# A change to a kernel

A Trainium2 kernel in raw Bass. Each change is traced through the code before it is run; then its result is given, and at the end why.

## The inputs

From the reference program:

~~~python
kernel_name = 'mk_flamingo_gated_d1_seqx_r4_0554d2'
~~~

The reference program's inputs, by name, type and shape:

~~~text
x: float32 [8, 256, 256]
ctx_768: float32 [8, 120, 192]
g_xattn: float32 [1]
g_ffn: float32 [1]
L0_xattn_Wq: float32 [256, 512]
L0_xattn_Wk: float32 [192, 512]
L0_xattn_Wv: float32 [192, 512]
L0_xattn_Wout: float32 [512, 256]
L0_xattn_bout: float32 [256]
L0_ffn_gate_w: float32 [256, 8]
L0_ffn_w_gate: float32 [8, 256, 512]
L0_ffn_w_up: float32 [8, 256, 512]
L0_ffn_w_down: float32 [8, 512, 256]
L0_ffn_ws_gate: float32 [256, 512]
L0_ffn_ws_up: float32 [256, 512]
L0_ffn_ws_down: float32 [512, 256]
~~~

## The kernel

This version passes the check below. Parts that the changes do not touch are left out, as marked.

~~~python
from contextlib import ExitStack
import concourse.bass as bass
from concourse import mybir
F32 = mybir.dt.float32
F32R = mybir.dt.float32r
U32 = mybir.dt.uint32
I32 = mybir.dt.int32
ALU = mybir.AluOpType
ACT = mybir.ActivationFunctionType
AX = mybir.AxisListType
P = 128
HEADS = 8
DH = 64
PAIRS = HEADS // 2
EPS = 1e-5
HI, LO = 0, 1
PASSES = ((HI, HI), (HI, LO), (LO, HI))
def build(nc, x, ctx_in, g_xattn, g_ffn, wq, wk, wv, wo, bout, gate_w, w_gate, w_up, w_down,
          ws_gate, ws_up, ws_down, out):
    B, S, H = x.shape
    _, M, C = ctx_in.shape
    INNER = HEADS * DH
    KT = H // P
    CT = 2
    CP = C // CT
    QT = S // P
    MT = INNER // P
    T = B * QT
    SCALE = DH ** -0.5
    N = B * S
    E, _, D = w_gate.shape
    KD = D // P
    TOP = 2
    R = QT * P
    SHARED = N // R
    ROUTED = N * TOP // R + E - 1
    TILES = SHARED + ROUTED
    SLOT_STEPS = 2 + 2 * 4
    LAST_PAIR = TILES // 2 * 2 - 2
    CUTS = SHARED - 2
    RW = H + 2
    IDC, WC = H, H + 1
    GW = 2 * KT * D
    RAW = GW + KD * H
    EARLY = 7
    xg = nc.dram_tensor("xg", (ROUTED * R, RW), F32, kind="Internal").ap()
    es = ExitStack()
    early = ExitStack()
    with es:
        def sb(name, shape, dt=F32):
            return es.enter_context(nc.sbuf_tensor(name, shape, dt))
        def sb_attn(name, shape, dt=F32):
            return early.enter_context(nc.sbuf_tensor(name, shape, dt))
        def sem(name):
            return es.enter_context(nc.semaphore(name))
        psum = es.enter_context(nc.psum_tensor("psum", [P, 8, 512], F32))
        SCORES = [psum[:, 0:2], psum[:, 2:4]]
        TURNED = [psum[:, 6:8], psum[:, 4:6]]
        BA0, BA1, BB0, BB1, BC0, BC1, BD, BE = (psum[:, n] for n in range(8))
        GATE, UP = [psum[:, 0], psum[:, 2]], [psum[:, 1], psum[:, 3]]
        YB, TXB = [psum[:, 4, 0:H], psum[:, 5, 0:H]], psum[:, 6]
# ... lines 62 to 64 left out
        tg = sb("tg", [P, 2])
        xr = [sb(f"xr{k}", [P, T, RW]) for k in range(TOP)]
# ... lines 67 to 76 left out
        before = sb("before", [P, P])
# ... lines 78 to 82 left out
        etab = sb("etab", [1, ROUTED + 2], I32)
        pos = sb("pos", [P, TOP, T], U32)
        pad = sb("pad", [P, QT, RW])
        wstage = sb_attn("wstage", [P, 4, 1024])
# ... lines 87 to 107 left out
        pT = sb_attn("pT", [M, 2, HEADS, S], F32R)
        oT = sb_attn("oT", [P, 2, PAIRS, S], F32R)
        rows = sb_attn("rows", [P, T, H])
        early.close()
        wgu = [sb(f"wgu{h}", [P, 2, 2 * KT, D // 2], F32R) for h in range(2)]
        wdn = [sb(f"wdn{h}", [P, 2, KD // 2, H], F32R) for h in range(2)]
        xin = sb("xin", [P, 2, QT, RW])
        tx = [sb(f"tx{n}", [P, 2, KT, R], F32R) for n in range(2)]
        meta = sb("meta", [P, 2, QT, 2])
        hid = sb("hid", [P, 2, 2 * R])
        hs = [sb(f"hs{h}", [P, 2, KD // 2, R], F32R) for h in range(2)]
        ys = sb("ys", [P, 2, QT, H])
        small = [sb_attn(f"small{n}", [P, T]) for n in range(6)]
        score = sb_attn("score", [P, T, E])
        shift = sb_attn("shift", [P, T, E])
        sel = [sb_attn(f"sel{k}", [P, T, E]) for k in range(TOP)]
        mask = sb_attn("mask", [P, T, E])
        inside = sb_attn("inside", [P, T, E])
        total = sb_attn("total", [P, T, E])
        cum = [sb_attn(f"cum{n}", [P, T, E]) for n in range(2)]
        slot = sb_attn("slot", [P, T, E])
        picked = [sb_attn(f"picked{k}", [P, T, E]) for k in range(TOP)]
        tokens_e = sb_attn("tokens_e", [P, E])
        square = sb_attn("square", [P, E, E])
        square2 = sb_attn("square2", [P, E, E])
# ... lines 133 to 139 left out
        raw = sb("raw", [P, E + 1, RAW])
# ... lines 141 to 182 left out
        s_added = sem("s_added")
        pad_ready, id_ready = sem("pad_ready"), sem("id_ready")
        s_gw, gw_hi, gw_lo = sem("s_gw"), sem("gw_hi"), sem("gw_lo")
        stat2_step, stat2_ready, stat2_passed = sem("stat2_step"), sem("stat2_ready"), sem("stat2_passed")
        var2_passed, rstd2_step, rstd2_ready = sem("var2_passed"), sem("rstd2_step"), sem("rstd2_ready")
        xn2_ready, row0_ready, row1_ready = sem("xn2_ready"), sem("row0_ready"), sem("row1_ready")
        x2_done, x2_hi, x2_lo = sem("x2_done"), sem("x2_hi"), sem("x2_lo")
        l_done, l_ready = sem("l_done"), sem("l_ready")
        route_step = sem("route_step")
        shifted, expd = sem("shifted"), sem("expd")
        mask_ready, prefix_done = sem("mask_ready"), sem("prefix_done")
        counts_ready, slot_step = sem("counts_ready"), sem("slot_step")
        pos_ready, etab_ready = sem("pos_ready"), sem("etab_ready")
        tx_done, tx_hi, tx_lo = sem("tx_done"), sem("tx_hi"), sem("tx_lo")
        gu_done, silu_ready, h_ready = sem("gu_done"), sem("silu_ready"), sem("h_ready")
        h_hi, h_lo = sem("h_hi"), sem("h_lo")
        d_done, y_ready = sem("d_done"), sem("y_ready")
        w_hi = [sem(f"w_hi{g}") for g in range(4)]
        w_lo = [sem(f"w_lo{g}") for g in range(4)]
        meta_ready, pool_passed = sem("meta_ready"), sem("pool_passed")
        def f32(ap):
            return ap.bitcast(F32)
        def flat(ap):
            return ap.rearrange("p a b -> p (a b)")
        def group_raw(e, g):
            w = raw[:, bass.ds(e, 1)].squeeze(1)
            if g < 2:
                return w[:, 0:GW].rearrange("p (a n) -> p a n", n=D)[:, :, g * (D // 2):(g + 1) * (D // 2)]
            n = KD // 2 * H
            return w[:, GW + (g - 2) * n:GW + (g - 1) * n].rearrange("p (a n) -> p a n", n=H)
        def group_split(g, part):
            return (wgu[g] if g < 2 else wdn[g - 2])[:, part]
        def expert(eng, t):
            return eng.value_load(etab[0:1, bass.ds(t - SHARED, 1)], min_val=0, max_val=E - 1)
        def over_tiles(eng, step, routed_from_here=None):
            def peeled(t):
                step(t, t % 2, lambda d: t + d >= SHARED)
# ... lines 220 to 229 left out
        def over_routed(eng, step):
            with eng.Fori(SHARED // 2, LAST_PAIR // 2) as u:
                for p in range(2):
                    step(u * 2 + p, p, lambda d: True)
            for t in range(LAST_PAIR, TILES):
                step(t, t % 2, lambda d: True)
        def cuts(t, routed):
            return t - CUTS if routed else 1
        def has(n):
            return not isinstance(n, int) or 0 <= n < B
        def is_last(b):
            return isinstance(b, int) and b == B
        def over_batches(eng, step, before_last=None):
            step(0)
            step(1)
            with eng.Fori(2, B - 2) as b:
                step(b)
            for b in range(B - 2, B + 1):
                if b == B and before_last:
                    before_last()
                step(b)
        def exists(t):
            return not isinstance(t, int) or t < TILES
        block = es.enter_context(nc.Block())
        @block.sync
        def _(sp):
            def load_expert(sp, e):
                gate, up, down = (w_gate[e], w_up[e], w_down[e]) if e < E else (ws_gate, ws_up, ws_down)
                for n, w in enumerate((gate, up)):
                    sp.dma_start(raw[:, e, n * KT * D:(n + 1) * KT * D].rearrange("p (k d) -> p k d", d=D),
                                 w.rearrange("(k p) d -> p k d", p=P)).then_inc(s_raw[e], 16)
                sp.dma_start(raw[:, e, GW:RAW].rearrange("p (m h) -> p m h", h=H),
                             down.rearrange("(m p) h -> p m h", p=P)).then_inc(s_raw[e], 16)
            x_rows = x.rearrange("b (j p) h -> p (b j) h", p=P)
            sp.dma_start(rows[:, 0:QT], x_rows[:, 0:QT]).then_inc(s_x0, 16)
            def load_matrix(n, w, k):
                part = w.shape[0] // k
                sp.dma_start(wstage[0:part, n].rearrange("p (k n) -> p k n", k=k),
                             w.rearrange("(k p) n -> p k n", k=k)).then_inc(s_w[n], 16)
# ... lines 269 to 281 left out
            def store_rows(b):
                sp.wait_ge(y_added, b + 1)
                sp.dma_start(out[bass.ds(b * S, S)].rearrange("(j p) h -> p j h", p=P),
                             rows[:, bass.ds(b * QT, QT)]).then_inc(s_rows, 16)
            def shared_rows(t):
                sp.dma_start(xin[:, t % 2, :, 0:H], xr[0][:, t * QT:(t + 1) * QT, 0:H]).then_inc(x_loaded[t % 2], 16)
            def residual(t):
                sp.dma_start(ys[:, t % 2], out[t * R:(t + 1) * R].rearrange("(j q) h -> q j h", q=P)) \
                    .then_inc(s_res[t % 2], 16)
            def slot_rows(start, p):
                sp.dma_start(xin[:, p], xg[bass.ds(start, R)].rearrange("(j q) c -> q j c", q=P)) \
                    .then_inc(x_loaded[p], 16)
# ... lines 294 to 303 left out
            later = {0: (6, 5), 1: (4,), 2: (3,), 3: (2,), 4: (1,), 5: (0,)}
            for t in range(SHARED):
                sp.wait_ge(tx_done, t + 1)
                if t + 2 < SHARED:
                    shared_rows(t + 2)
                if t + 1 < SHARED:
                    if t >= 1:
                        sp.wait_ge(s_stored[(t + 1) % 2], 16 * ((t + 1) // 2))
                    residual(t + 1)
                for e in later.get(t, ()):
                    if e == 1:
                        sp.wait_ge(etab_ready, 1)
                    load_expert(sp, e)
                if t == SHARED - 2:
                    sp.wait_ge(s_slots, 16 * TOP * T)
                    slot_rows(0, 0)
                    sp.wait_ge(tx_done, SHARED)
                    slot_rows(R, 1)
                sp.wait_ge(y_ready, t + 1)
                sp.dma_start(out[t * R:(t + 1) * R].rearrange("(j q) h -> q j h", q=P), ys[:, t % 2]) \
                    .then_inc(s_stored[t % 2], 16)
            def refill(t, p, routed):
                if exists(t + 2):
                    start = t * R + (2 * R - N)
                    if not isinstance(t, int):
                        start = sp.snap(start)
                    sp.wait_ge(tx_done, t + 1)
                    sp.sem_inc(sp_passed, 1)
                    sp.wait_ge(meta_ready, t - (SHARED - 1))
                    slot_rows(start, p)
            over_routed(sp, refill)
            sp.wait_ge(s_added, 16 * QT * ROUTED)
        @block.gpsimd
        def _(pool):
            nc.gpsimd.memset(ident[:], 0.0).then_inc(const_ready, 1)
            nc.gpsimd.memset(half[:], -0.5).then_inc(const_ready, 1)
            pool.wait_ge(const_ready, 2)
            nc.gpsimd.affine_select(out=ident[:], in_=ident[:], compare_op=ALU.not_equal, fill=1.0,
                                    base=0, pattern=[[-1, P]], channel_multiplier=1).then_inc(ident_ready, 1)
            pool.dma_start(gx[:, 0:1], g_xattn.partition_broadcast(P)).then_inc(s_g, 16)
            pool.dma_start(gx[:, 1:2], g_ffn.partition_broadcast(P)).then_inc(s_g, 16)
            pool.dma_start(bias[:], bout.partition_broadcast(P)).then_inc(s_b, 16)
            def context(n):
                pool.wait_ge(cT_done, n)
                nc.gpsimd.tensor_copy(cbuf[:], crow[:, bass.ds(n, 1)].squeeze(1)).then_inc(ctx_ready, 1)
            def prepare(n):
                pool.wait_ge(stat_ready, n + 1)
                pool.sem_inc(var_passed, 1)
                nc.gpsimd.tensor_scalar(vare[:], mv[:, :, 1], EPS, None, ALU.add).then_inc(rstd_step, 1)
                pool.wait_ge(rstd_step, n + 1)
                nc.gpsimd.tensor_tensor(rstd[:], vare[:], half[:], ALU.pow).then_inc(rstd_ready, 1)
            def prepare2(n):
                pool.wait_ge(stat2_ready, n + 1)
                pool.sem_inc(pool_passed, 1)
                nc.gpsimd.tensor_scalar(vare2[:], mv2[:, :, 1], EPS, None, ALU.add).then_inc(rstd2_step, 1)
                pool.wait_ge(rstd2_step, n + 1)
                nc.gpsimd.tensor_tensor(rstd2[:], vare2[:], half[:], ALU.pow).then_inc(rstd2_ready, 1)
            def keep_rows(n):
                pool.wait_ge(xn2_ready, n + 1)
                nc.gpsimd.tensor_copy(xr[1][:, bass.ds(n * QT, QT), 0:H], xn2[:]).then_inc(row1_ready, 1)
            def normalise(b, j):
                pool.wait_ge(rden_ready, QT * b + j + 1)
                nc.gpsimd.tensor_tensor(prob[:, j], prob[:, j], rden[:, j].unsqueeze(2).to_broadcast([P, HEADS, M]),
                                        ALU.mult).then_inc(norm_ready, 1)
            def add_bias(b):
                pool.wait_ge(xn_ready, b + 1)
                r = rows[:, bass.ds(b * QT, QT)]
                nc.gpsimd.tensor_tensor(r, r, bias[:].unsqueeze(1).to_broadcast([P, QT, H]),
                                        ALU.add).then_inc(biased, 1)
            def step(b):
                if has(b - 2):
# ... lines 375 to 386 left out
            prepare(0)
            nc.gpsimd.memset(f32(kz[:]), 0.0).then_inc(zero_ready, 1)
            pool.wait_ge(s_c, 16)
            context(0)
            nc.gpsimd.memset(f32(vz[:]), 0.0).then_inc(zero_ready, 1)
            nc.gpsimd.memset(pad[:], 0.0).then_inc(pad_ready, 1)
            pool.wait_ge(pad_ready, 1)
            nc.gpsimd.iota(pad[:, :, IDC].bitcast(I32), pattern=[[P, QT]], base=N, channel_multiplier=1) \
                .then_inc(pad_ready, 1)
            for k in range(TOP):
                nc.gpsimd.iota(xr[k][:, :, IDC].bitcast(I32), pattern=[[P, T]], base=0, channel_multiplier=1) \
                    .then_inc(id_ready, 1)
            nc.gpsimd.memset(ones[:], 1.0).then_inc(const_ready, 1)
            for t in (more, before):
                nc.gpsimd.memset(t[:], 1.0).then_inc(const_ready, 1)
            nc.gpsimd.iota(count_i[:], pattern=[[1, ROUTED]], base=0, channel_multiplier=0).then_inc(const_ready, 1)
            pool.wait_ge(const_ready, 6)
            nc.gpsimd.affine_select(out=more[:], in_=more[:], compare_op=ALU.is_gt, fill=0.0, base=0,
                                    pattern=[[-1, E], [1, E]], channel_multiplier=0).then_inc(const_ready, 1)
            nc.gpsimd.affine_select(out=before[:], in_=before[:], compare_op=ALU.is_gt, fill=0.0, base=0,
                                    pattern=[[1, P]], channel_multiplier=-1).then_inc(const_ready, 1)
            prepare(1)
            pool.wait_ge(s_b, 16)
            pool.wait_ge(tanh_ready, 1)
            nc.gpsimd.tensor_scalar(bias[:], bias[:], tg[:, 0:1], None, ALU.mult).then_inc(bias_ready, 1)
            pool.wait_ge(bias_ready, 1)
            over_batches(pool, step)
            split_low_shared = [group_raw(E, g) for g in range(4)]
            for g in (1, 2):
                pool.wait_ge(w_hi[g], 1)
                nc.gpsimd.tensor_tensor(group_split(g, LO), split_low_shared[g], f32(group_split(g, HI)),
                                        ALU.subtract).then_inc(w_lo[g], 1)
            prepare2(B - 1)
            keep_rows(B - 1)
            slot_steps = 0
            src = total
            pool.wait_ge(counts_ready, 1)
            for n, d in enumerate((1, 2, 4, 8)):
                dst = cum[n % 2]
                nc.gpsimd.tensor_copy(dst[:, 0:d], src[:, 0:d]).then_inc(slot_step, 1)
                nc.gpsimd.tensor_tensor(dst[:, d:T], src[:, d:T], src[:, 0:T - d], ALU.add).then_inc(slot_step, 1)
                slot_steps += 2
                pool.wait_ge(slot_step, slot_steps)
                src = dst
            nc.gpsimd.tensor_tensor(slot[:], src[:], total[:], ALU.subtract).then_inc(slot_step, 1)
            pool.wait_ge(slot_step, slot_steps + 1)
            nc.gpsimd.tensor_tensor(slot[:], slot[:], inside[:], ALU.add).then_inc(slot_step, 1)
            pool.wait_ge(id_ready, TOP)
            pool.wait_ge(row0_ready, B)
            pool.wait_ge(row1_ready, B)
            pool.wait_ge(pos_ready, 1)
            pool.wait_ge(s_pad, 16 * ROUTED)
            for j in range(T):
                for k in range(TOP):
                    pool.indirect_dma_start(out=xg, out_offset=bass.IndirectOffsetOnAxis(ap=pos[:, k, j:j + 1], axis=0),
                                            in_=xr[k][:, j, :], in_offset=None).then_inc(s_slots, 16)
            def split_low(number, g, e):
                pool.wait_ge(w_hi[g], number)
                nc.gpsimd.tensor_tensor(group_split(g, LO), group_raw(e, g), f32(group_split(g, HI)),
                                        ALU.subtract).then_inc(w_lo[g], 1)
            def copy_meta(t, p):
                pool.wait_ge(x_loaded[p], (t // 2 + 1) * 16 if isinstance(t, int) else t * 8 + (16 - 8 * p))
                pool.sem_inc(pool_passed, 1)
                nc.gpsimd.tensor_copy(meta[:, p], xin[:, p, :, IDC:RW]).then_inc(meta_ready, 1)
            def tile(t, p, routed):
                if exists(t + 1):
                    e1 = expert(pool, t + 1)
                    split_low(cuts(t + 1, True), 1, e1)
                    split_low(cuts(t + 1, True), 2, e1)
                if isinstance(t, int) or routed(-1):
                    pool.wait_ge(s_added, t * (16 * QT) - 16 * QT * SHARED)
                    pool.sem_inc(pool_passed, 1)
                if exists(t + 1):
                    copy_meta(t + 1, 1 - p)
                pool.wait_ge(y_ready, t + 1)
                pool.sem_inc(pool_passed, 1)
                for j in range(QT):
                    pool.indirect_dma_start(
                        out=out, out_offset=bass.IndirectOffsetOnAxis(ap=meta[:, p, j, 0:1].bitcast(U32), axis=0),
                        in_=ys[:, p, j], in_offset=None, compute_op=ALU.add).then_inc(s_added, 16)
            pool.wait_ge(etab_ready, 1)
            for e in range(E):
# ... lines 469 to 484 left out
        def _(act):
            def matrix_high(n):
                w, part = ((wq_s, P), (wk_s, CP), (wv_s, CP), (wo_s, P))[n]
                act.wait_ge(s_w[n], 16)
                nc.scalar.copy(w[:, HI].rearrange("p k n -> p (k n)"), wstage[0:part, n]).then_inc(whi_ready, 1)
            def transposed(n):
                act.wait_ge(xT_done, n + 1)
                nc.scalar.copy(xT[:, HI].rearrange("p k s -> p (k s)"), BC1).then_inc(xT_hi, 1)
            def transposed_context(n):
                act.wait_ge(cT_done, n + 1)
                nc.scalar.copy(cT[:, HI].rearrange("p k s -> p (k s)"), BC1[0:CP, 0:CT * M]).then_inc(cT_hi, 1)
            def projected(n):
                for i, bank in enumerate((BA0, BA1)):
                    act.wait_ge(q_done, 2 * n + i + 1)
                    nc.scalar.mul(qT[:, HI, 2 * i:2 * i + 2].rearrange("p k s -> p (k s)"), bank, SCALE) \
                        .then_inc(q_hi, 1)
            def projected_keys(n):
                act.wait_ge(k_done, n + 1)
                act.wait_ge(zero_ready, 1)
                for a in range(2):
                    r = slice(a * DH, (a + 1) * DH)
                    i = nc.scalar.copy(kz[r, HI, :, a], BB0[r, 0:MT * M].rearrange("p (m k) -> p m k", k=M))
                i.then_inc(k_hi, 1)
            def exp(b, j):
                act.wait_ge(max_ready, QT * b + j + 1)
                sc = SCORES[j][:, :, 0:4 * M].rearrange("p c (h k) -> p c h k", k=M)
                for h in range(HEADS):
                    i = nc.scalar.activation(prob[:, j, h], sc[:, h // 4, h % 4], ACT.Exp, bias=mx[:, j, h:h + 1],
                                             accum_out=den[:, j, h:h + 1])
                i.then_inc(exp_ready, 1)
            def values(b):
                act.wait_ge(v_done, b + 1)
                act.wait_ge(zero_ready, 2)
                v = vz[:, HI].rearrange("p (g a) (c d) -> p g (a c) d", a=2, c=2)[:, :, 0:4:3]
                nc.scalar.copy(v, BE[0:M].rearrange("p (g a d) -> p g a d", g=PAIRS, a=2)).then_inc(v_hi, 1)
            def turned(b):
                for i in range(2):
                    act.wait_ge(p_done, 2 * b + i + 1)
                    nc.scalar.copy(pT[:, HI, 4 * i:4 * i + 4].rearrange("p (c h) s -> p c (h s)", c=2),
                                   TURNED[i][0:M]).then_inc(p_hi, 1)
            def attended(b, i):
                act.wait_ge(o_done, 2 * b + i + 1)
                nc.scalar.copy(oT[:, HI, 2 * i:2 * i + 2].rearrange("p k s -> p (k s)"), (BD, BC0)[i]).then_inc(o_hi, 1)
            def normed(n):
                act.wait_ge(xn2_ready, n + 1)
                nc.scalar.copy(xr[0][:, bass.ds(n * QT, QT), 0:H], xn2[:]).then_inc(row0_ready, 1)
                act.wait_ge(x2_done, n + 1)
                nc.scalar.copy(flat(x2T[:, HI]), BC0).then_inc(x2_hi, 1)
            def split_high(t, g, e):
                nc.scalar.copy(group_split(g, HI), group_raw(e, g)).then_inc(w_hi[g], 1)
            def rows_high(t, p):
                act.wait_ge(tx_done, t + 1)
                nc.scalar.copy(flat(tx[p][:, HI]), TXB).then_inc(tx_hi, 1)
# ... lines 538 to 560 left out
            def shared_high():
                act.wait_ge(s_raw[E], 48)
                for g in range(4):
                    split_high(0, g, E)
# ... lines 565 to 568 left out
            act.wait_ge(s_g, 32)
            nc.scalar.activation(tg[:], gx[:], ACT.Tanh).then_inc(tanh_ready, 1)
            projected(0)
            matrix_high(2)
# ... lines 573 to 577 left out
            def silu(t, h):
                act.wait_ge(gu_done, t * 2 + h + 1)
                nc.scalar.activation(hid[:, h], GATE[h], ACT.Silu).then_inc(silu_ready, 1)
            def hidden_high(t, h):
                act.wait_ge(h_ready, t * 2 + h + 1)
                nc.scalar.copy(flat(hs[h][:, HI]), hid[:, h]).then_inc(h_hi, 1)
# ... lines 584 to 588 left out
            def tile(t, p, routed):
                e1 = expert(act, t + 1) if exists(t + 1) and routed(1) else None
                e2 = expert(act, t + 2) if exists(t + 2) and routed(2) else None
                late = isinstance(t, int) and t == SHARED - 1
                if exists(t + 1) and not late:
                    rows_high(t + 1, 1 - p)
                begun = isinstance(t, int) and t == 0
                if begun:
                    act.wait_ge(shifted, 1)
                    nc.scalar.activation(score[:], shift[:], ACT.Exp).then_inc(expd, 1)
                else:
                    silu(t, 1)
                if isinstance(t, int) and t == 1:
                    act.wait_ge(prefix_done, 1)
                    nc.scalar.copy(flat(inside[:]), BE[:, 0:T * E])
                    nc.scalar.copy(flat(total[:]), BE[:, T * E:2 * T * E]).then_inc(counts_ready, 1)
                if e1 is not None:
                    split_high(t + 1, 1, e1)
                if not begun:
                    hidden_high(t, 1)
                if e1 is not None:
                    act.wait_ge(d_done, t * 2 + 1)
                    split_high(t + 1, 2, e1)
                if late:
                    rows_high(t + 1, 1 - p)
                if exists(t + 1):
                    silu(t + 1, 0)
                    if e2 is not None:
                        split_high(t + 2, 0, e2)
                    hidden_high(t + 1, 0)
                if e1 is not None:
                    act.wait_ge(d_done, t * 2 + 2)
                    split_high(t + 1, 3, e1)
            def all_weights():
                act.wait_ge(etab_ready, 1)
                for e in range(E):
                    act.wait_ge(s_raw[e], 48)
            over_tiles(act, tile, all_weights)
        @block.vector
        def _(dve):
            def low(dst, src, hi, done):
                nc.vector.tensor_tensor(dst, src, hi, ALU.subtract).then_inc(done, 1)
            def matrix_low(n):
                w, part = ((wq_s, P), (wk_s, CP), (wv_s, CP), (wo_s, P))[n]
                dve.wait_ge(whi_ready, n + 1)
                low(flat(w[:, LO]), wstage[0:part, n], flat(f32(w[:, HI])), wlo_ready)
            def statistics(n):
                for j in range(QT):
                    nc.vector.bn_stats(stats[:, j], rows[:, bass.ds(n * QT + j, 1)].squeeze(1)).then_inc(stat_step, 1)
                dve.wait_ge(stat_step, QT * n + QT)
                dve.sem_inc(stat_passed, 1)
                for j in range(QT):
                    i = nc.vector.bn_aggr(mv[:, j], stats[:, j])
                i.then_inc(stat_ready, 1)
            def layer_norm(n):
                dve.wait_ge(stat_ready, n + 1)
                dve.wait_ge(rstd_ready, n + 1)
                dve.wait_ge(xT_done, n)
                for j in range(QT):
                    i = nc.vector.tensor_scalar(xn[:, j], rows[:, bass.ds(n * QT + j, 1)].squeeze(1), mv[:, j, 0:1],
                                                rstd[:, j:j + 1], ALU.subtract, ALU.mult)
                i.then_inc(xn_ready, 1)
            def transposed(n):
                dve.wait_ge(xT_hi, n + 1)
                low(flat(xT[:, LO]), BC1, flat(f32(xT[:, HI])), xT_lo)
            def transposed_context(n):
                dve.wait_ge(cT_hi, n + 1)
                low(flat(cT[:, LO]), BC1[0:CP, 0:CT * M], flat(f32(cT[:, HI])), cT_lo)
            def projected(n):
                for i, bank in enumerate((BA0, BA1)):
                    dve.wait_ge(q_hi, 2 * n + i + 1)
                    part = slice(2 * i, 2 * i + 2)
                    nc.vector.scalar_tensor_tensor(
                        out=flat(qT[:, LO, part]), in0=bank, scalar=SCALE, in1=flat(f32(qT[:, HI, part])),
                        op0=ALU.mult, op1=ALU.subtract).then_inc(q_lo, 1)
            def projected_keys(n):
                dve.wait_ge(k_hi, n + 1)
                for a in range(2):
                    r = slice(a * DH, (a + 1) * DH)
                    i = nc.vector.tensor_tensor(kz[r, LO, :, a], BB0[r, 0:MT * M].rearrange("p (m k) -> p m k", k=M),
                                                f32(kz[r, HI, :, a]), ALU.subtract)
                i.then_inc(k_lo, 1)
            def maximum(b, j):
                dve.wait_ge(s_done, QT * b + j + 1)
                sc = SCORES[j][:, :, 0:4 * M].rearrange("p c (h k) -> p c h k", k=M)
                nc.vector.tensor_reduce(mx[:, j].rearrange("p (c h) -> p c h", c=2), sc, AX.X, ALU.max,
                                        negate=True).then_inc(max_ready, 1)
            def denominator(b, j):
                dve.wait_ge(exp_ready, QT * b + j + 1)
                nc.vector.reciprocal(rden[:, j], den[:, j]).then_inc(rden_ready, 1)
            def values(b):
                dve.wait_ge(v_hi, b + 1)
                v = [vz[:, w].rearrange("p (g a) (c d) -> p g (a c) d", a=2, c=2)[:, :, 0:4:3] for w in (HI, LO)]
                low(v[LO], BE[0:M].rearrange("p (g a d) -> p g a d", g=PAIRS, a=2), f32(v[HI]), v_lo)
            def turned(b):
                for i in range(2):
                    dve.wait_ge(p_hi, 2 * b + i + 1)
                    q = [pT[:, w, 4 * i:4 * i + 4].rearrange("p (c h) s -> p c (h s)", c=2) for w in (HI, LO)]
                    low(q[LO], TURNED[i][0:M], f32(q[HI]), p_lo)
            def attended(b):
                for i, bank in enumerate((BD, BC0)):
                    dve.wait_ge(o_hi, 2 * b + i + 1)
                    part = slice(2 * i, 2 * i + 2)
                    low(flat(oT[:, LO, part]), bank, flat(f32(oT[:, HI, part])), o_lo)
            def add(b):
                dve.wait_ge(y_done, b + 1)
                dve.wait_ge(biased, b + 1)
                r = flat(rows[:, bass.ds(b * QT, QT)])
                nc.vector.scalar_tensor_tensor(out=r, in0=BC1, scalar=tg[:, 0:1], in1=r, op0=ALU.mult,
                                               op1=ALU.add).then_inc(y_added, 1)
            def statistics2(n):
                dve.wait_ge(y_added, n + 1)
                dve.sem_inc(stat2_passed, 1)
                for j in range(QT):
                    nc.vector.bn_stats(stats2[:, j], rows[:, bass.ds(n * QT + j, 1)].squeeze(1)).then_inc(stat2_step, 1)
                dve.wait_ge(stat2_step, QT * n + QT)
                dve.sem_inc(stat2_passed, 1)
                for j in range(QT):
                    i = nc.vector.bn_aggr(mv2[:, j], stats2[:, j])
                i.then_inc(stat2_ready, 1)
            def layer_norm2(n):
                dve.wait_ge(stat2_ready, n + 1)
                dve.wait_ge(rstd2_ready, n + 1)
                for j in range(QT):
                    i = nc.vector.tensor_scalar(xn2[:, j], rows[:, bass.ds(n * QT + j, 1)].squeeze(1), mv2[:, j, 0:1],
                                                rstd2[:, j:j + 1], ALU.subtract, ALU.mult)
                i.then_inc(xn2_ready, 1)
            def normed(n):
                dve.wait_ge(x2_hi, n + 1)
                low(flat(x2T[:, LO]), BC0, flat(f32(x2T[:, HI])), x2_lo)
            def logits(n):
                dve.wait_ge(l_done, n + 1)
                nc.vector.tensor_copy(logit[:, bass.ds(n * QT, QT)], BC0[:, 0:QT * E].rearrange("p (j e) -> p j e", e=E)) \
                    .then_inc(l_ready, 1)
            def rows_low(t, p):
                dve.wait_ge(tx_hi, t + 1)
                low(flat(tx[p][:, LO]), TXB, flat(f32(tx[p][:, HI])), tx_lo)
            def split_low(number, g, e):
                dve.wait_ge(w_hi[g], number)
                low(group_split(g, LO), group_raw(e, g), f32(group_split(g, HI)), w_lo[g])
# ... lines 729 to 764 left out
            def shared_low():
                split_low(1, 0, E)
                split_low(1, 3, E)
# ... lines 768 to 784 left out
            def hidden(t, h):
                dve.wait_ge(silu_ready, t * 2 + h + 1)
                nc.vector.tensor_tensor(hid[:, h], hid[:, h], UP[h], ALU.mult).then_inc(h_ready, 1)
            def hidden_low(t, h):
                dve.wait_ge(h_hi, t * 2 + h + 1)
                low(flat(hs[h][:, LO]), hid[:, h], flat(f32(hs[h][:, HI])), h_lo)
            over_batches(dve, step, shared_low)
            layer_norm2(B - 1)
            hidden(0, 0)
            hidden_low(0, 0)
            normed(B - 1)
            hidden(0, 1)
            hidden_low(0, 1)
            logits(B - 1)
            steps = [0]
            def then(i):
                steps[0] += 1
                i.then_inc(route_step, 1)
                dve.wait_ge(route_step, steps[0])
            V = nc.vector
            s0, s1, s2, s3, s4, s5 = (t[:] for t in small)
            def over_e(ap):
                return ap.unsqueeze(2).to_broadcast([P, T, E])
            dve.wait_ge(l_ready, B)
            then(V.tensor_reduce(s0, logit[:], AX.X, ALU.max))
            V.tensor_tensor(shift[:], logit[:], over_e(s0), ALU.subtract).then_inc(shifted, 1)
            def best(k, src, top):
                then(V.tensor_reduce(top, src[:], AX.X, ALU.max))
                then(V.tensor_tensor(equal[:], src[:], over_e(top), ALU.is_equal))
                then(V.tensor_tensor(equal[:], equal[:], first[:].unsqueeze(1).to_broadcast([P, T, E]), ALU.mult))
                then(V.tensor_reduce(s5, equal[:], AX.X, ALU.max))
                then(V.tensor_tensor(sel[k][:], equal[:], over_e(s5), ALU.is_equal))
            def softmax_and_first_choice():
                dve.wait_ge(const_ready, 8)
                V.tensor_copy(count[:], count_i[:])
                dve.wait_ge(expd, 1)
                then(V.tensor_reduce(s1, score[:], AX.X, ALU.add))
                then(V.reciprocal(s2, s1))
                then(V.tensor_tensor(score[:], score[:], over_e(s2), ALU.mult))
                then(V.tensor_scalar(first[:], count[:, 0:E], -1.0, float(E), ALU.mult, ALU.add))
                V.tensor_scalar(count_r[:], count[:, 0:E], float(R), None, ALU.mult)
                best(0, score, s0)
            def second_choice():
                then(V.scalar_tensor_tensor(out=rest[:], in0=sel[0][:], scalar=-2.0, in1=score[:], op0=ALU.mult,
                                            op1=ALU.add))
                best(1, rest, s1)
                V.tensor_tensor(mask[:], sel[0][:], sel[1][:], ALU.add).then_inc(mask_ready, 1)
            def weights_and_bases():
                then(V.tensor_tensor(s2, s0, s1, ALU.add))
                then(V.tensor_scalar(s3, s2, 1e-20, None, ALU.add))
                then(V.reciprocal(s4, s3))
                then(V.tensor_scalar(s5, s4, tg[:, 1:2], None, ALU.mult))
                V.tensor_tensor(xr[0][:, :, WC], s0, s5, ALU.mult)
                then(V.tensor_tensor(xr[1][:, :, WC], s1, s5, ALU.mult))
                dve.wait_ge(counts_ready, 1)
                then(V.tensor_reduce(tokens_e[:], total[:].rearrange("p t e -> p e t"), AX.X, ALU.add))
                then(V.tensor_tensor(square[:], tokens_e[:].unsqueeze(2).to_broadcast([P, E, E]),
                                     count_r[:].unsqueeze(1).to_broadcast([P, E, E]), ALU.is_gt))
                then(V.tensor_reduce(tiles_e[:], square[:], AX.X, ALU.add))
                then(V.tensor_tensor(square2[:], more[:], tiles_e[:].unsqueeze(1).to_broadcast([P, E, E]), ALU.mult))
                then(V.tensor_reduce(base_e[:], square2[:], AX.X, ALU.add))
                then(V.tensor_scalar(tiles_e[:], base_e[:], float(R), None, ALU.mult))
            def slots():
                dve.wait_ge(slot_step, SLOT_STEPS)
                then(V.tensor_tensor(slot[:], slot[:], tiles_e[:].unsqueeze(1).to_broadcast([P, T, E]), ALU.add))
                for k in range(TOP):
                    i = V.tensor_tensor(picked[k][:], sel[k][:], slot[:], ALU.mult)
                then(i)
                for k in range(TOP):
                    i = V.tensor_reduce(small[k][:], picked[k][:], AX.X, ALU.add)
                then(i)
                V.tensor_copy(pos[:, 0], s0)
                V.tensor_copy(pos[:, 1], s1).then_inc(pos_ready, 1)
            def owners():
                then(V.tensor_tensor(owner[:], base_e[0:1].unsqueeze(1).to_broadcast([1, ROUTED, E]),
                                     count[0:1].unsqueeze(2).to_broadcast([1, ROUTED, E]), ALU.is_gt))
                then(V.tensor_reduce(owner_f[:], owner[:], AX.X, ALU.add))
                V.tensor_copy(etab[0:1, 0:ROUTED], owner_f[:]).then_inc(etab_ready, 1)
            pieces = (softmax_and_first_choice, second_choice, weights_and_bases, slots, owners)
            def weigh_shared(t):
                dve.wait_ge(d_done, t * 2 + 2)
                dve.wait_ge(s_res[t % 2], 16 * (t // 2 + 1))
                for j in range(QT):
                    i = V.scalar_tensor_tensor(out=ys[:, t % 2, j], in0=YB[j], scalar=tg[:, 1:2], in1=ys[:, t % 2, j],
                                               op0=ALU.mult, op1=ALU.add)
                i.then_inc(y_ready, 1)
            def weigh(t, p, routed):
                dve.wait_ge(d_done, t * 2 + 2)
                dve.wait_ge(meta_ready, t - (SHARED - 1))
                if isinstance(t, int) and t - 2 < SHARED:
                    dve.wait_ge(s_stored[p], 16 * (SHARED // 2))
                else:
                    dve.wait_ge(s_added, t * (16 * QT) - 16 * QT * (SHARED + 1))
                for j in range(QT):
                    i = V.tensor_scalar(ys[:, p, j], YB[j], meta[:, p, j, 1:2], None, ALU.mult)
                i.then_inc(y_ready, 1)
            def tile(t, p, routed, between=None):
                e0 = expert(dve, t) if routed(0) else None
                e2 = expert(dve, t + 2) if exists(t + 2) and routed(2) else None
                late = isinstance(t, int) and t == SHARED - 1
                if exists(t + 1) and not late:
                    rows_low(t + 1, 1 - p)
                if e0 is not None:
                    split_low(cuts(t, True), 3, e0)
                if not isinstance(t, int) or t > 0:
                    hidden(t, 1)
                    hidden_low(t, 1)
                if between:
                    between()
                if late:
                    rows_low(t + 1, 1 - p)
                if exists(t + 1):
                    hidden(t + 1, 0)
                    if e2 is not None:
                        split_low(cuts(t + 2, True), 0, e2)
                    hidden_low(t + 1, 0)
                if e0 is not None:
                    weigh(t, p, routed)
                else:
                    weigh_shared(t)
            for t in range(SHARED):
                tile(t, t % 2, lambda d: t + d >= SHARED, pieces[2 * t] if 2 * t < len(pieces) else None)
                if 2 * t + 1 < len(pieces):
                    pieces[2 * t + 1]()
                if t == SHARED - 3:
                    dve.wait_ge(etab_ready, 1)
                    for e in range(E):
                        dve.wait_ge(s_raw[e], 48)
            tile(SHARED, 0, lambda d: d >= 0)
            tile(SHARED + 1, 1, lambda d: True)
            with dve.Fori(SHARED // 2 + 1, LAST_PAIR // 2) as u:
                for p in range(2):
                    tile(u * 2 + p, p, lambda d: True)
            for t in range(LAST_PAIR, TILES):
                tile(t, t % 2, lambda d: True)
        @block.tensor
        def _(pe):
            pe.wait_ge(ident_ready, 1)
            def transposes(n):
                pe.wait_ge(xn_ready, n + 1)
                if has(n - 2):
                    pe.wait_ge(p_lo, 2 * n - 2)
                for k in range(KT):
                    for j in range(QT):
                        i = nc.tensor.transpose(BC1[:, k * S + j * P:k * S + j * P + P], xn[:, j, k * P:(k + 1) * P],
                                                ident[:])
                i.then_inc(xT_done, 1)
            def context_transposes(n):
                pe.wait_ge(ctx_ready, n + 1)
                pe.wait_ge(xT_lo, n + 1)
                for k in range(CT):
                    i = nc.tensor.transpose(BC1[0:CP, k * M:(k + 1) * M], cbuf[:, k * CP:(k + 1) * CP],
                                            ident[0:M, 0:M])
                i.then_inc(cT_done, 1)
            def product(dst, lhs, rhs, ks):
                for n, k in enumerate(ks):
                    for u, (a, c) in enumerate(PASSES):
                        i = nc.tensor.matmul(dst, lhs(a, k), rhs(c, k), start=(n == 0 and u == 0),
                                             stop=(n == len(ks) - 1 and u == 2))
                return i
            def projections(n):
                pe.wait_ge(xT_lo, n + 1)
                if has(n - 1):
                    pe.wait_ge(exp_ready, QT * n - 1)
                pe.wait_ge(wlo_ready, 1)
                for h, bank in enumerate((BA0, BA1)):
                    for m in range(2):
                        mt = 2 * h + m
                        i = product(bank[:, m * S:(m + 1) * S], lambda a, k: wq_s[:, a, k, mt * P:(mt + 1) * P],
                                    lambda a, k: xT[:, a, k], range(KT))
                    i.then_inc(q_done, 1)
            def projected_keys(n):
                pe.wait_ge(cT_lo, n + 1)
                pe.wait_ge(wlo_ready, 2)
                if has(n - 1):
                    pe.wait_ge(exp_ready, QT * n)
                for m in range(MT):
                    i = product(BB0[:, m * M:(m + 1) * M], lambda a, k: wk_s[:, a, k, m * P:(m + 1) * P],
                                lambda a, k: cT[:, a, k], range(CT))
                i.then_inc(k_done, 1)
            def scores(b):
                pe.wait_ge(q_lo, 2 * b + 2)
                pe.wait_ge(k_lo, b + 1)
                for j in range(QT):
                    for m in range(PAIRS):
                        i = product(SCORES[j][:, m // 2, (m % 2) * 2 * M:(m % 2 + 1) * 2 * M],
                                    lambda a, k: qT[:, a, m, j * P:(j + 1) * P],
                                    lambda a, k: kz[:, a, m].rearrange("p a k -> p (a k)"), (0,))
                    i.then_inc(s_done, 1)
            def values(b):
                if has(b - 1):
                    pe.wait_ge(p_lo, 2 * b)
                pe.wait_ge(wlo_ready, 3)
                product(BE[0:M], lambda a, k: cT[:, a, k], lambda a, k: wv_s[:, a, k], range(CT)) \
                    .then_inc(v_done, 1)
# ... lines 980 to 993 left out
            def attend(b):
                for i, bank in enumerate((BD, BC0)):
                    pe.wait_ge(p_lo, 2 * b + i + 1)
                    for g in range(2):
                        h = 4 * i + 2 * g
                        t = product(bank[:, g * S:(g + 1) * S], lambda a, k: vz[:, a, k],
                                    lambda a, k: pT[:, a, k], (h, h + 1))
                    t.then_inc(o_done, 1)
            def project_out(b):
                pe.wait_ge(o_lo, 2 * b + 2)
                pe.wait_ge(wlo_ready, 4)
                for j in range(QT):
                    t = product(BC1[:, j * H:(j + 1) * H], lambda a, k: oT[:, a, k, j * P:(j + 1) * P],
                                lambda a, k: wo_s[:, a, k], range(MT))
                t.then_inc(y_done, 1)
            def transposes2(n):
                pe.wait_ge(xn2_ready, n + 1)
                if has(n + 1):
                    pe.wait_ge(o_lo, 2 * n + 4)
                for k in range(KT):
                    for j in range(QT):
                        i = nc.tensor.transpose(BC0[:, k * S + j * P:k * S + j * P + P], xn2[:, j, k * P:(k + 1) * P],
                                                ident[:])
                i.then_inc(x2_done, 1)
            def logits(n):
                pe.wait_ge(x2_lo, n + 1)
                pe.wait_ge(gw_lo, 1)
                for j in range(QT):
                    i = product(BC0[:, j * E:(j + 1) * E], lambda a, k: x2T[:, a, k, j * P:(j + 1) * P],
                                lambda a, k: gw_s[:, a, k], range(KT))
                i.then_inc(l_done, 1)
            def rows_in(t, p):
                pe.wait_ge(x_loaded[p], (t // 2 + 1) * 16 if isinstance(t, int) else t * 8 + (16 - 8 * p))
                if isinstance(t, int) and t == 0:
                    pe.wait_ge(o_lo, 2 * B - 1)
                else:
                    pe.wait_ge(tx_lo, t)
                for k in range(KT):
                    for j in range(QT):
                        i = nc.tensor.transpose(TXB[:, k * R + j * P:k * R + j * P + P], xin[:, p, j, k * P:(k + 1) * P],
                                                ident[:])
                i.then_inc(tx_done, 1)
            def gate_up(t, p, h, routed):
                pe.wait_ge(w_lo[h], cuts(t, routed))
                pe.wait_ge(tx_lo, t + 1)
                if not isinstance(t, int) or t >= 1:
                    pe.wait_ge(h_ready, t * 2 + h - 1)
                for c, bank in ((0, GATE[h]), (1, UP[h])):
                    for m in range(KD // 2):
                        i = product(bank[:, m * R:(m + 1) * R],
                                    lambda a, k: wgu[h][:, a, c * KT + k, m * P:(m + 1) * P],
                                    lambda a, k: tx[p][:, a, k], range(KT))
                i.then_inc(gu_done, 1)
# ... lines 1047 to 1081 left out
            def count_prefixes():
                pe.wait_ge(mask_ready, 1)
                m = mask[:].rearrange("p t e -> p (t e)")
                nc.tensor.matmul(BE[:, 0:T * E], before[:], m, start=True, stop=True)
                nc.tensor.matmul(BE[:, T * E:2 * T * E], ones[:], m, start=True, stop=True).then_inc(prefix_done, 1)
            def down(t, h, routed):
                pe.wait_ge(w_lo[2 + h], cuts(t, routed))
                pe.wait_ge(h_lo, t * 2 + h + 1)
                if isinstance(t, int) and t == 0 and h == 0:
# ... lines 1091 to 1100 left out
            def tile(t, p, routed):
                late = isinstance(t, int) and t == SHARED - 1
                if exists(t + 1) and not late:
                    rows_in(t + 1, 1 - p)
                if not isinstance(t, int) or t > 0:
                    gate_up(t, p, 1, routed(0))
                down(t, 0, routed(0))
                if isinstance(t, int) and t == 1:
                    count_prefixes()
                if late:
                    rows_in(t + 1, 1 - p)
                if exists(t + 1):
                    gate_up(t + 1, 1 - p, 0, routed(1))
                down(t, 1, routed(0))
            over_tiles(pe, tile)
_INS = ['x', 'ctx_768', 'g_xattn', 'g_ffn', 'L0_xattn_Wq', 'L0_xattn_Wk', 'L0_xattn_Wv', 'L0_xattn_Wout',
        'L0_xattn_bout', 'L0_ffn_gate_w', 'L0_ffn_w_gate', 'L0_ffn_w_up', 'L0_ffn_w_down', 'L0_ffn_ws_gate',
        'L0_ffn_ws_up', 'L0_ffn_ws_down']
_OUT = (8, 256, 256)
_SPARE = 256
def kernel(**inputs):
# ... lines 1122 to 1127 left out
    for name in _INS:
        a = _np.ascontiguousarray(inputs[name])
        arrays[f"in_{name}_dram"] = a
        args.append(nc.dram_tensor(f"in_{name}_dram", a.shape, _mybir.dt.from_np(a.dtype), kind="ExternalInput").ap())
    out = nc.dram_tensor("out_dram", (_OUT[0] * _OUT[1] + _SPARE, _OUT[2]), _mybir.dt.float32, kind="ExternalOutput").ap()
# ... lines 1133 to 1136 left out
~~~

## The check

Each version is built for the chip and then run in the instruction-level simulator with its race detector on. The run must end, and the outputs must be finite and agree with the reference within bounds. A version can fail by a data race, a semaphore race, a deadlock, NaN or inf, wrong values, a read of memory that it has not written, or a refusal by the build. The simulator fills memory that was never written with NaN and refuses most reads of bytes that still belong to an earlier tile.

## Change 1, to the kernel above

~~~diff
--- before.py
+++ after.py
@@ -117,7 +117,8 @@
         hid = sb("hid", [P, 2, 2 * R])
         hs = [sb(f"hs{h}", [P, 2, KD // 2, R], F32R) for h in range(2)]
         ys = sb("ys", [P, 2, QT, H])
-        small = [sb_attn(f"small{n}", [P, T]) for n in range(6)]
+        small = [sb_attn(f"small{n}", [P, T]) for n in range(7)]
+        slot_f = [sb_attn(f"slot_f{k}", [P, T]) for k in range(TOP)]
         score = sb_attn("score", [P, T, E])
         shift = sb_attn("shift", [P, T, E])
         sel = [sb_attn(f"sel{k}", [P, T, E]) for k in range(TOP)]
@@ -192,6 +193,7 @@
         shifted, expd = sem("shifted"), sem("expd")
         mask_ready, prefix_done = sem("mask_ready"), sem("prefix_done")
         counts_ready, slot_step = sem("counts_ready"), sem("slot_step")
+        sum_ready, weight_ready = sem("sum_ready"), sem("weight_ready")
         pos_ready, etab_ready = sem("pos_ready"), sem("etab_ready")
         tx_done, tx_hi, tx_lo = sem("tx_done"), sem("tx_hi"), sem("tx_lo")
         gu_done, silu_ready, h_ready = sem("gu_done"), sem("silu_ready"), sem("h_ready")
@@ -431,6 +433,13 @@
             nc.gpsimd.tensor_tensor(slot[:], src[:], total[:], ALU.subtract).then_inc(slot_step, 1)
             pool.wait_ge(slot_step, slot_steps + 1)
             nc.gpsimd.tensor_tensor(slot[:], slot[:], inside[:], ALU.add).then_inc(slot_step, 1)
+            top1, top2, part, scale = (small[n][:] for n in (0, 1, 4, 6))
+            pool.wait_ge(sum_ready, 1)
+            nc.gpsimd.tensor_scalar(scale, part, tg[:, 1:2], None, ALU.mult).then_inc(weight_ready, 1)
+            pool.wait_ge(weight_ready, 1)
+            nc.gpsimd.tensor_tensor(xr[0][:, :, WC], top1, scale, ALU.mult).then_inc(weight_ready, 1)
+            nc.gpsimd.tensor_tensor(xr[1][:, :, WC], top2, scale, ALU.mult).then_inc(weight_ready, 1)
+            pool.wait_ge(weight_ready, 3)
             pool.wait_ge(id_ready, TOP)
             pool.wait_ge(row0_ready, B)
             pool.wait_ge(row1_ready, B)
@@ -802,7 +811,7 @@
                 i.then_inc(route_step, 1)
                 dve.wait_ge(route_step, steps[0])
             V = nc.vector
-            s0, s1, s2, s3, s4, s5 = (t[:] for t in small)
+            s0, s1, s2, s3, s4, s5, _ = (t[:] for t in small)
             def over_e(ap):
                 return ap.unsqueeze(2).to_broadcast([P, T, E])
             dve.wait_ge(l_ready, B)
@@ -829,13 +838,10 @@
                                             op1=ALU.add))
                 best(1, rest, s1)
                 V.tensor_tensor(mask[:], sel[0][:], sel[1][:], ALU.add).then_inc(mask_ready, 1)
-            def weights_and_bases():
                 then(V.tensor_tensor(s2, s0, s1, ALU.add))
                 then(V.tensor_scalar(s3, s2, 1e-20, None, ALU.add))
-                then(V.reciprocal(s4, s3))
-                then(V.tensor_scalar(s5, s4, tg[:, 1:2], None, ALU.mult))
-                V.tensor_tensor(xr[0][:, :, WC], s0, s5, ALU.mult)
-                then(V.tensor_tensor(xr[1][:, :, WC], s1, s5, ALU.mult))
+                V.reciprocal(s4, s3).then_inc(sum_ready, 1)
+            def bases_and_slots():
                 dve.wait_ge(counts_ready, 1)
                 then(V.tensor_reduce(tokens_e[:], total[:].rearrange("p t e -> p e t"), AX.X, ALU.add))
                 then(V.tensor_tensor(square[:], tokens_e[:].unsqueeze(2).to_broadcast([P, E, E]),
@@ -844,23 +850,23 @@
                 then(V.tensor_tensor(square2[:], more[:], tiles_e[:].unsqueeze(1).to_broadcast([P, E, E]), ALU.mult))
                 then(V.tensor_reduce(base_e[:], square2[:], AX.X, ALU.add))
                 then(V.tensor_scalar(tiles_e[:], base_e[:], float(R), None, ALU.mult))
-            def slots():
                 dve.wait_ge(slot_step, SLOT_STEPS)
                 then(V.tensor_tensor(slot[:], slot[:], tiles_e[:].unsqueeze(1).to_broadcast([P, T, E]), ALU.add))
                 for k in range(TOP):
                     i = V.tensor_tensor(picked[k][:], sel[k][:], slot[:], ALU.mult)
                 then(i)
                 for k in range(TOP):
-                    i = V.tensor_reduce(small[k][:], picked[k][:], AX.X, ALU.add)
+                    i = V.tensor_reduce(slot_f[k][:], picked[k][:], AX.X, ALU.add)
                 then(i)
-                V.tensor_copy(pos[:, 0], s0)
-                V.tensor_copy(pos[:, 1], s1).then_inc(pos_ready, 1)
+                for k in range(TOP):
+                    i = V.tensor_copy(pos[:, k], slot_f[k][:])
+                i.then_inc(pos_ready, 1)
             def owners():
                 then(V.tensor_tensor(owner[:], base_e[0:1].unsqueeze(1).to_broadcast([1, ROUTED, E]),
                                      count[0:1].unsqueeze(2).to_broadcast([1, ROUTED, E]), ALU.is_gt))
                 then(V.tensor_reduce(owner_f[:], owner[:], AX.X, ALU.add))
                 V.tensor_copy(etab[0:1, 0:ROUTED], owner_f[:]).then_inc(etab_ready, 1)
-            pieces = (softmax_and_first_choice, second_choice, weights_and_bases, slots, owners)
+            pieces = (softmax_and_first_choice, second_choice, bases_and_slots, owners)
             def weigh_shared(t):
                 dve.wait_ge(d_done, t * 2 + 2)
                 dve.wait_ge(s_res[t % 2], 16 * (t // 2 + 1))
@@ -895,13 +901,14 @@
                     rows_low(t + 1, 1 - p)
                 if exists(t + 1):
                     hidden(t + 1, 0)
-                    if e2 is not None:
-                        split_low(cuts(t + 2, True), 0, e2)
-                    hidden_low(t + 1, 0)
                 if e0 is not None:
                     weigh(t, p, routed)
                 else:
                     weigh_shared(t)
+                if exists(t + 1):
+                    hidden_low(t + 1, 0)
+                if e2 is not None:
+                    split_low(cuts(t + 2, True), 0, e2)
             for t in range(SHARED):
                 tile(t, t % 2, lambda d: t + d >= SHARED, pieces[2 * t] if 2 * t < len(pieces) else None)
                 if 2 * t + 1 < len(pieces):
~~~

### Trace

1. Hunks in order.
 - `small` grows from 6 to 7 tiles, and `slot_f` is new (2 tiles of [P, T]). All come from `sb_attn`.
 - Two new semaphores: `sum_ready` and `weight_ready`.
 - The gpsimd queue gains three weight instructions after the last `slot` addition. They read `small[0]`, `small[1]`, `small[4]`, `small[6]` and `tg`, and write `small[6]` and column WC of both `xr`.
 - The unpacking of `small` takes seven names.
 - The vector queue drops its weight instructions. `V.reciprocal(s4, s3)` now signals `sum_ready`.
 - `bases_and_slots` merges two pieces. Slot sums go to `slot_f` instead of `small[k]`.
 - `pieces` has four entries instead of five.
 - In the vector `tile`, `weigh` moves before `hidden_low(t + 1, 0)` and before the split of weight group 0.

2. Constants. B = 8, S = 256 and H = 256 give N = 2048, QT = 2, T = 16, KT = 2, R = 256 and SHARED = 8. `later` names experts 0 to 6 and EARLY is 7, so E = 8 and ROUTED = 16 + 7 = 23. A gate bank holds KD // 2 blocks of R = 256 in 512 columns, so D = 512 fits. RAW is then 4 * 512 + 4 * 256 = 3072 words, or 12 KiB per expert.

3. Does the moved `weigh` deadlock? At t = 0, `weigh_shared(0)` waits for `d_done` 2, from `down(0, 1)`. Ahead of that PE has `rows_in(1)`, `down(0, 0)` and `gate_up(1, 0)`, the last needing `h_ready` 1 and the shared split of group 0. None needs `hidden_low(1, 0)`. At t = 8, `gate_up(9, 0)` needs `w_lo[0]` at 9 - 6 = 3, and that split now ends vector tile 7, ahead of tile 8. A middle routed trip repeats this, and at t = 30 the final `exists(t + 1)` is false. The first consumer of the moved `h_lo` is `down(t + 1, 0)`, later on PE than `down(t, 1)`. No cycle forms in the printed lines.

4. Does the move expose `hid` or `wgu[0]`? `hid[:, 0]` is rewritten by `silu(t + 2, 0)`, behind `gate_up(t + 2, 0)`, which PE issues after `down(t + 1, 0)` has waited for `h_lo` 2t + 3. That is the increment of `hidden_low(t + 1, 0)`. The low half of `wgu[0]` is rewritten after `hidden(t + 1, 0)`, which waits for `silu_ready`, itself behind `gu_done` of the previous reader. Both close.

5. Can the merged piece stall? `pieces[2]` runs inside tile 1 after `hidden_low(1, 1)`. It needs `counts_ready`: PE issues `count_prefixes` after `down(1, 0)`, which needs `h_lo` 3 from the end of tile 0, and `mask_ready` comes from `pieces[1]` after tile 0. It then needs `slot_step` 10, and gpsimd gives 8 + 1 + 1 = 10 before the new `pool.wait_ge(sum_ready, 1)`. `sum_ready` is already signalled by `pieces[1]`. No stall.

6. Are the new gpsimd operands legal and written? All are SBUF, with no PSUM among them. `s0` and `s1` were finished under `then` waits before the reciprocal, and `small[4]` is released by `sum_ready`. `scale` is written, and `pool.wait_ge(weight_ready, 1)` precedes both readers. `tg` was waited for through `tanh_ready`. The WC columns are complete at `weight_ready` 3, before the scatters. `keep_rows` touches columns 0:H and the iotas column IDC, so no overlap. Slot sums no longer overwrite `s0` and `s1`, so the vector queue does not clobber what gpsimd reads.

7. Who reuses the bytes of `small`? `small` is taken through `sb_attn`, from the `early` stack, after the first `early.close()`. `raw` is taken from `es` afterwards. Lines 133 to 139 are left out, so the second release is not visible. The printed use implies it: scratch stays on the releasable stack, and the SP loop has `if e == 1: sp.wait_ge(etab_ready, 1)` before loading the last two experts. Expert weights have no data dependence on `etab`, so that wait makes sense only as a fence that the routing scratch is dead. `small` is the first scratch after `ys`, so it falls at the start of `raw`, in `raw[:, 0]`. The scratch is roughly 9 KiB, below the 12 KiB of one expert.

8. Does the fence still cover every scratch access? Before the change, the last gpsimd scratch access was the `slot` addition, with its `slot_step` increment. `slots` waits for `SLOT_STEPS`, and `owners` signals `etab_ready` later on the same queue. So `etab_ready` implied that gpsimd was done with scratch.

9. After the change, gpsimd issues three more scratch accesses behind the tenth `slot_step` increment: the read of `small[4]` with the write of `small[6]`, then reads of `small[0]`, `small[1]` and `small[6]`. Their increments go to `weight_ready`, whose only waits are on gpsimd itself. The vector queue can pass `slot_step` 10, run `slots` and `owners`, and signal `etab_ready` with none of these finished.

10. Could another chain order them before the load of expert 0? SP issues that load at t = 5, after `tx_done` 6, `y_ready` 5 and `etab_ready`. The scatters following the weights signal `s_slots`, but SP waits for it only at t = SHARED - 2 = 6. The shared tiles use the `w_lo` value 1, which for groups 1 and 2 is signalled by gpsimd before the weights. Vector tiles 0 to 5 wait for nothing gpsimd produces after `slot_step`. So the DMA into `raw[:, 0]` is unordered against gpsimd's reads and write of `small`. In time the weights probably finish several tiles earlier, so values would likely survive. The ordering is still missing, and the Trainium skill's overview page calls unsynchronised concurrent access to the same memory a real hazard, with engines synchronising only through semaphores.

11. Weighing. The tile reorder, the merged piece and the operands close. The remaining fault is that the fence on `etab_ready` no longer covers the gpsimd accesses to `small`, whose bytes the expert 0 load reuses. The reservation is the unseen release in lines 133 to 139, though the fence and `sb_attn` point strongly to it. The forecast is a data race reported between the weight instructions on gpsimd and the load into `raw`.

Verdict before the run: it fails with a data race (chance of passing: 14 in 100).

### Result

The version failed with a data race.

~~~text
RaceCondition: Single-core race (core 0)
WRITE(raw) without proper synchronization with prior op READ(small0) which is Pool instruction #110, but this WRITE is only synchronized with Pool instructions through #108. The current op is SDMA packets on HWDGE queue of SP (qSPDynamicHW) engines 0,1,2,3,4,5,6,7,8,9,10,11,12,13,14,15 (#84 on engine 0).
Prior Instruction I-426 :  PL TensorTensor wait:S[weight_ready]>=1 out=[dt.float32@xr0_set+257:[[4128, 128], [258, 16]]] in=[dt.float32@small0_set:[[16, 128], [1, 16]], dt.float32@small6_set:[[16, 128], [1, 16]]] op=AluOpType.mult  update:S[weight_ready]++1
Current Instruction I-169 :  SP DMACopy out=[dt.float32@raw_set:[[27648, 128], [512, 2], [1, 512]]] in=[dt.float32@in_L0_ffn_w_gate_dram_set:[[512, 128], [65536, 2], [1, 512]]] queue=qSPDynamicHW mode=Copy oob_is_err=True cce_op=AluOpType.bypass single_packet=False ant_dge_precooked=True  update:S[s_raw0]+=16
~~~

## Trying a fix

Steps 9 and 10 found it: I-426, Pool #110, reads small0, while the load I-169 into raw is ordered only through Pool #108. Before signalling etab_ready, the vector queue must wait for weight_ready 3, covering #110 and the other two; that restores the existing fence for SP.

~~~diff
--- before.py
+++ after.py
@@ -866,4 +866,5 @@
                                      count[0:1].unsqueeze(2).to_broadcast([1, ROUTED, E]), ALU.is_gt))
                 then(V.tensor_reduce(owner_f[:], owner[:], AX.X, ALU.add))
+                dve.wait_ge(weight_ready, 3)
                 V.tensor_copy(etab[0:1, 0:ROUTED], owner_f[:]).then_inc(etab_ready, 1)
             pieces = (softmax_and_first_choice, second_choice, bases_and_slots, owners)
~~~

All three weight instructions then finish before etab_ready, which SP awaits before loading experts 1 and 0. The wait counts every increment of weight_ready, so none can race it. Its inputs, sum_ready and the slot steps, come before owners, so no cycle forms. The remaining risk is a fault of the reordered vector tile that the first race hid; the printed waits close it. No memory or semaphore is added. Chance of passing: 88 in 100.

The patched version passed the check.

The run confirms that ordering the Pool weight instructions before `etab_ready` clears the race in the simulator; the patched version was not run on a chip. It cures the fault and keeps the whole change. The vector queue, and through `etab_ready` the other queues that wait for it, now also wait for the weights, so some freedom to overlap is given up. SP could instead wait for `weight_ready` 3 beside its own wait for `etab_ready`.

## Why change 1 failed

The deciding rule is in the Trainium skill's architecture overview: engines synchronise only through semaphores, and unsynchronised access to the same memory is a real hazard. Before the change the weights ran on the vector queue, each batch closed by `then`, before `owners` signalled `etab_ready`. A chip has the same missing order, so corrupted routing weights are possible there, though the load comes several tiles later; not run.

The trace in hindsight. Steps 8 to 10 decided it, and their ordering argument holds on recount. Step 9 still names `slots`, which the change merged into `bases_and_slots`; the wait for `SLOT_STEPS` is the same.

Step 7 rested on left-out lines: the second release and the "roughly 9 KiB" of scratch. The result settles the overlap of `small0` with expert 0's part of `raw`, but not the scratch total. Step 2's E = 8 is confirmed by the message's row of 27648 = 9 * 3072. The patched version keeps the tile reorder and the merged piece that steps 3 to 5 cleared, so their clearance holds in the simulator.

To carry over. When work on early-released scratch moves to another engine, find the semaphore that permits reuse of those bytes and check that its chain covers the last access on the new engine, reads included.
